# A change to a kernel

A Trainium2 kernel in raw Bass. Each change is traced through the code before it is run; then its result is given, and at the end why.

## The inputs

From the reference program:

~~~python
kernel_name = 'mk_gps_d2_gnn_r32_d03c0d'
~~~

The reference program's inputs, by name, type and shape:

~~~text
x: float32 [128, 768]
src: int32 [2048]
dst: int32 [2048]
edge_attr_256: float32 [2048, 256]
L0_gnn_Wn: float32 [768, 768]
L0_gnn_bn: float32 [768]
L0_gnn_We: float32 [768, 256]
L0_gnn_be: float32 [768]
L0_gnn_W1: float32 [3, 768, 1536]
L0_gnn_b1: float32 [3, 768]
L0_gnn_ln_g: float32 [3, 768]
L0_gnn_ln_b: float32 [3, 768]
L0_gnn_W2: float32 [3, 768, 768]
L0_gnn_b2: float32 [3, 768]
L0_gnn_Wqkv: float32 [2304, 768]
L0_gnn_bqkv: float32 [2304]
L0_gnn_Wo: float32 [768, 768]
L0_gnn_bo: float32 [768]
L0_mix_w_qkv: float32 [2304, 768]
L0_mix_w_proj: float32 [768, 768]
L0_mix_b_proj: float32 [768]
L0_ffn_router_w: float32 [4, 768]
L0_ffn_router_b: float32 [4]
L0_ffn_w1: float32 [4, 768, 1536]
L0_ffn_b1: float32 [4, 1536]
L0_ffn_w2: float32 [4, 1536, 768]
L0_ffn_b2: float32 [4, 768]
L0_ffn_ln_g: float32 [768]
L0_ffn_ln_b: float32 [768]
L1_gnn_W1: float32 [768, 768]
L1_gnn_att_src1: float32 [768]
L1_gnn_att_dst1: float32 [768]
L1_gnn_b1: float32 [768]
L1_gnn_W2: float32 [768, 768]
L1_gnn_att_src2: float32 [768]
L1_gnn_att_dst2: float32 [768]
L1_gnn_b2: float32 [768]
L1_mix_w_qkv: float32 [768, 2304]
L1_mix_w_proj: float32 [768, 768]
L1_mix_b_proj: float32 [768]
L1_ffn_router_w: float32 [768, 8]
L1_ffn_router_b: float32 [8]
L1_ffn_w1: float32 [8, 768, 64]
L1_ffn_w2: float32 [8, 768, 64]
L1_ffn_w3: float32 [8, 64, 768]
~~~

## The kernel

This version passes the check below. Parts that the changes do not touch are left out, as marked.

~~~python
import numpy as np
import concourse.bass as bass
from concourse import mybir
from contextlib import ExitStack
P = 128
D = 768
HALF = D // 2
KT = D // P
E_EDGES = 2048
ET = E_EDGES // P
DE = 256
L_GNN = 3
CH = KT * HALF
SLOTS = 8
H0, DH0 = 8, D // 8
HM, DM = 12, D // 12
TOP_K = 2
E_FFN, E_MOE, HID = 4, 8, 64
FH = E_MOE * HID
EPS = 1e-5
C_WN = 0
C_LOOP = 2
C_QKV = C_LOOP + 8 * L_GNN
C_MIXP = C_QKV + 6
C_WO = C_MIXP + 2
C_FFN = C_WO + 2
C_GAT1 = C_FFN + 8 * E_FFN
# ... lines 28 to 34 stand in the diff
QUARTERS = [(0, 0), (1, 0), (0, 1), (0, 2), (0, 3), (1, 1), (1, 2), (1, 3)]
B_BN, B_B1, B_B2, B_QKV, B_BO, B_MIX0, B_GAT2, B_MIX1 = 0, 1, 4, 7, 10, 11, 12, 13
N_BIAS = 14
K_ID, K_IOTA, K_ONE, K_AVG, K_EPS, K_W4, K_D4, K_W8, K_HALF = 0, 128, 256, 384, 512, 513, 517, 521, 529
N_CST = 530
G_G, G_B, G_GB1, G_RW0, G_RB0, G_RW1, G_RB1 = 0, 18, 36, 42, 66, 70, 118
N_COLS = 126
V_AS1, V_AD1, V_AS2, V_AD2, V_LG, V_LB = range(6)
def gps_kernel(nc, x, src, dst, edge, w_edge, be_row, chunks, moe_w, bias_rows, gate_b2, cols, vecs,
               cst, sel, out):
    f32, bf16, i32 = mybir.dt.float32, mybir.dt.bfloat16, mybir.dt.int32
    ALU, ACT, AX = mybir.AluOpType, mybir.ActivationFunctionType, mybir.AxisListType.X
    ctx = ExitStack()
    with ctx:
        sems = {}
        def S(name):
            if name not in sems:
                sems[name] = ctx.enter_context(nc.semaphore(name))
            return sems[name]
        def sb(name, shape, dt=f32):
            return ctx.enter_context(nc.sbuf_tensor(name, shape, dt))
        ring = sb("ring", [P, SLOTS, CH])
        early = sb("early", [P, 2, CH])
        moe = sb("moe", [P, 4 * CH])
        vec = sb("vec", [P, 6, D])
        X = sb("X", [P, D])
        nodes = sb("nodes", [P, D])
        nodT = sb("nodT", [P, KT, P])
        agg = sb("agg", [P, KT, P])
        ept = sb("ept", [P, 780])
        xnt = sb("xnt", [P, 780])
        zh = sb("zh", [P, 2, D])
        mix = sb("mix", [P, 3, D])
        blk = sb("blk", [P, 3072])
        con = sb("con", [P, N_CST])
        col = sb("col", [P, N_COLS])
        selb = sb("selb", [96, N_BIAS * P], bf16)
        btab = sb("btab", [96, 3 * D], bf16)
        b2f = sb("b2f", [E_FFN, D])
# ... lines 74 to 78 left out
        sd_b = sb("sd_b", [P, 2, ET], bf16)
        iota_b = sb("iota_b", [P, P], bf16)
        st = sb("st", [P, 2, 6])
        mv = sb("mv", [P, 2])
        std = sb("std", [P, 1])
        rstd = sb("rstd", [P, 1])
        sm = sb("sm", [P, 3, 16])
        rt = sb("rt", [P, 96])
# ... lines 87 to 96 stand in the diff
        xnT = xnt[:, 0:D].rearrange("p (k n) -> p k n", k=KT)
        eptT = ept[:, 0:D].rearrange("p (k n) -> p k n", k=KT)
        hT = zh[:, 1, :].rearrange("p (k n) -> p k n", k=KT)
# ... lines 100 to 102 left out
        ohb = moe[:, 4096:7168].bitcast(bf16).rearrange("p (a t n) -> p a t n", a=3, t=ET)
# ... lines 104 to 107 left out
        bsrc = early[0:96, 0, :]
        B = [ctx.enter_context(nc.psum_tensor(f"B{i}", [P, 512], f32)) for i in range(8)]
# ... lines 110 to 163 left out
        def _(pe):
            mm = nc.tensor.matmul
            def transposes(src_tiles, bank, rows=P):
                for i, t in enumerate(src_tiles):
                    last = nc.tensor.transpose(bank[0:rows, i * P:(i + 1) * P], t, ident)
                return last
            def tiles(row, half, n=3, w=P):
                return [row[:, (half * n + i) * w:(half * n + i + 1) * w] for i in range(n)]
# ... lines 172 to 177 stand in the diff
                        before[k]()
                    last = mm(bank[:, 0:HALF], lhsT[:, k, :], chunk[:, k * HALF:(k + 1) * HALF],
                              start=start and k == 0, stop=stop and k == KT - 1)
                return last
            def ring_unit(c, turn, bank, lhsT, **kw):
                pe.wait_ge(S(f"slot{c % SLOTS}"), 16 * (turn + 1))
                unit(bank, lhsT, ring[:, c % SLOTS, :], **kw).then_inc(S("units_done"), 1)
            pe.wait_ge(S("con_loaded"), 16)
# ... lines 186 to 194 stand in the diff
                bias(B[2 + h], B_BN, h, start=False, stop=True).then_inc(S("wn_done"), 1)
# ... lines 196 to 222 left out
            with pe.Fori(0, L_GNN) as l:
                for h in range(2):
                    pe.wait_ge(S("nodes_ready"), 2 * l + (h + 1))
                    transposes(tiles(nodes, h), B[6 + h]).then_inc(S("nodes_tr"), 1)
                for h in range(2):
                    pe.wait_ge(S(f"b{4 + h}_free"), l + 1)
                    for i in range(3):
                        f = 3 * h + i
# ... lines 231 to 237 stand in the diff
                    ring_unit(C_LOOP + h, l + (C_LOOP + h) // SLOTS, B[h], nodT, stop=False)
# ... lines 239 to 251 left out
                for h in range(2):
# ... lines 253 to 255 left out
                    ring_unit(c, l + c // SLOTS, B[2 + h], hT,
                              before={KT // 2: lambda: pe.wait_ge(S("hT1_saved"), l + 1)} if h == 0 else {})
                c = C_LOOP + 7
                ring_unit(c, l + c // SLOTS, B[5], xnT, start=True)
# ... lines 260 to 280 stand in the diff
            kT = blk[0:DH0, 1024:2048]
# ... lines 282 to 307 left out
            for h in range(2):
# ... lines 309 to 316 stand in the diff
                pe.wait_ge(S("probT_saved"), h + 1)
                for i in range(4):
                    o = 4 * h + i
# ... lines 320 to 349 stand in the diff
            def up(i):
                s, q = QUARTERS[i]
                bank = B[i % 4]
                if i >= 4:
                    pe.wait_ge(S("act_ready"), i - 3)
                if q == 0:
# ... lines 356 to 361 stand in the diff
                           .rearrange("p a n -> p (a n)"), start=k == 0, stop=False)
                    if s == 1:
                        last.then_inc(S("units_done"), E_FFN)
                else:
                    c = R_EXP + FFN_ORDER.index((s, q))
                    pe.wait_ge(S(f"slot{c % SLOTS}"), 16 * (c // SLOTS + 1))
                    unit(bank, nodT, ring[:, c % SLOTS, :], start=True, stop=False).then_inc(S("units_done"), 1)
                if i == 0:
                    pe.wait_ge(S("selx_ready"), 1)
                mm(bank[:, 0:HALF], selx[:, s * P:(s + 1) * P], btab[:, D + q * HALF:D + (q + 1) * HALF],
                   start=False, stop=True).then_inc(S("up_done"), 1)
            def turn(i):
                pe.wait_ge(S("act_ready"), i + 1)
                if i >= 2:
                    pe.wait_ge(S("heT_saved"), i - 1)
                transposes([act_s[:, i % 2, j * P:(j + 1) * P] for j in range(3)], B[4 + i % 2]).then_inc(S("act_tr"), 1)
            def down(s, g):
                for h in range(2):
                    c = R_EXP + FFN_ORDER.index((s, 4 + 2 * g + h))
                    pe.wait_ge(S("heT_saved"), QUARTERS.index((s, 2 * g + 1)) + 1)
                    ring_unit(c, c // SLOTS, B[6 + h], heT[s][:, 6 * g:6 * g + 6, :], stop=s == 1 and g == 1)
            pe.wait_ge(S("routed"), 1)
            mine = [pe.value_load(eidx[0:1, s:s + 1], min_val=0, max_val=E_FFN - 1) for s in range(TOP_K)]
            up(0)
            up(1)
# ... lines 387 to 421 stand in the diff
                pe.wait_ge(S("diag_ready"), g + 1)
                mm(bank[:, 0:P], con[:, K_ONE:K_ONE + P], blk[:, 0:P], start=True, stop=True).then_inc(S("spread_done"), 1)
            def alpha_turn(g, bank):
# ... lines 425 to 431 stand in the diff
            h1 = agg[:, :, :].rearrange("p k n -> p (k n)")
# ... lines 433 to 452 left out
            for h in range(2):
                for i in range(3):
                    g = 3 * h + i
# ... lines 456 to 463 stand in the diff
                    g = 3 * h + i
# ... lines 465 to 467 left out
            for h in range(2):
# ... lines 469 to 479 stand in the diff
                mm(B[h][:, 0:HALF], alT, h2[:, h * HALF:(h + 1) * HALF], start=False,
                   stop=True).then_inc(S("x3_done"), 1)
            for h in range(2):
                pe.wait_ge(S("xl3_ready"), h + 1)
                transposes(tiles(nodes, h), B[4 + h]).then_inc(S("xl3_tr"), 1)
# ... lines 485 to 495 left out
            pe.wait_ge(S("moe_h_ready"), 1)
# ... lines 497 to 502 stand in the diff
                    last = mm(B[h][:, 0:HALF], ept[:, k * P:(k + 1) * P], moe[:, o:o + HALF],
# ... lines 504 to 506 left out
        def _(act):
            A = nc.scalar.activation
            chain = [0]
            def link(ins):
                chain[0] += 1
                ins.then_inc(S("act_chain"), 1)
                act.wait_ge(S("act_chain"), chain[0])
# ... lines 514 to 516 left out
            def save(out_ap, in_ap, name):
                A(out_ap, in_ap, ACT.Copy).then_inc(S(name), 1)
            def h3(bank):
                return bank[:, 0:HALF]
            def flat(t, h):
                return t[:, 3 * h:3 * h + 3, :].rearrange("p k n -> p (k n)")
            act.wait_ge(S("first_set"), 1)
            A(std[:, :], mv[:, 1:2], ACT.Sqrt).then_inc(S("first_root"), 1)
# ... lines 525 to 531 stand in the diff
            save(eat.rearrange("p k n -> p (k n)"), B[4][:, 0:2 * P], "b4_free")
            act.wait_ge(S("ept_done"), 1)
            save(flat(eptT, 0), h3(B[0]), "ept_saved")
# ... lines 535 to 541 stand in the diff
                    last = A(hT[:, f, :], B[6][:, f * P:(f + 1) * P], ACT.Relu,
                             scale=col[:, bass.ds(l * KT + (G_G + f), 1)],
                             bias=col[:, bass.ds(l * KT + (G_B + f), 1)])
                last.then_inc(S("hT0_saved"), 1)
                act.wait_ge(S("units_done"), l * 8 + (C_LOOP + 5))
                A(mix[:, bass.ds(l, 1), 0:HALF].rearrange("p a n -> p (a n)"), h3(B[4]), ACT.Copy).then_inc(S("b4_free"), 1)
# ... lines 548 to 569 stand in the diff
                act.wait_ge(S("shifted"), h + 1)
                pr = blk[:, 2048 + 512 * h:2560 + 512 * h]
                A(pr, pr, ACT.Exp, scale=DH0 ** -0.5).then_inc(S("probs_ready"), 1)
            act.wait_ge(S("probs_tr"), 1)
            save(blk[:, 0:512], B[2][:, :], "probT_saved")
# ... lines 575 to 590 stand in the diff
                s = QUARTERS[i][0]
                act.wait_ge(S("up_done"), i + 1)
                if i >= 2:
# ... lines 594 to 603 stand in the diff
                act.wait_ge(S("act_tr"), i + 1)
                A(heT[s][:, q // 2, q % 2 * HALF:(q % 2 + 1) * HALF], h3(B[4 + i % 2]), ACT.Copy).then_inc(S("heT_saved"), 1)
# ... lines 606 to 611 left out
            turned(7)
# ... lines 613 to 619 stand in the diff
            save(flat(agg, 1), h3(B[1]), "h1_saved")
            act.wait_ge(S("gat_logit"), 1)
            A(blk[:, P:2 * P], blk[:, P:2 * P], ACT.Exp).then_inc(S("gat_exp"), 1)
# ... lines 623 to 625 left out
            for h in range(2):
                act.wait_ge(S("gat1_done"), h + 1)
                for i in range(3):
                    f = 3 * h + i
                    last = A(blk[:, 1024 + f * P:1024 + (f + 1) * P], B[6 + h][:, i * P:(i + 1) * P], ACT.Relu,
                             bias=col[:, G_GB1 + f:G_GB1 + f + 1])
                last.then_inc(S("g1T_saved"), 1)
            for h in range(2):
# ... lines 634 to 640 stand in the diff
                for o in range(2):
                    rows = slice(64 * o, 64 * o + 64)
# ... lines 643 to 655 left out
            save(blk[:, 2048 + HALF:2048 + D], h3(B[5]), "lin1T_saved")
# ... lines 657 to 662 stand in the diff
            A(z[:, 0:FH], B[2][:, :], ACT.Silu).then_inc(S("silu_ready"), 1)
            act.wait_ge(S("moe_h_tr"), 1)
            save(ept[:, 0:512], B[7][:, :], "moe_hT_saved")
# ... lines 666 to 676 stand in the diff
                return t[:, 0:HALF], t[:, HALF:D]
            def flat(t, h):
                return t[:, 3 * h:3 * h + 3, :].rearrange("p k n -> p (k n)")
            def stats(h, ap):
                link(V.bn_stats(st[:, h, :], ap))
            def spread_of(k):
                if in_loop[0]:
                    V.tensor_copy(rt[:, 64:65], st[:, 0, 0:1])
                V.bn_aggr(mv[:, :], st[:, :, :].rearrange("p a b -> p (a b)")).then_inc(S("var_ready"), 1)
                dve.wait_ge(S("std_ready"), k)
                link(V.reciprocal(rstd[:, :], std[:, :]))
            def norm(o, i):
                return V.tensor_scalar(o, i, mv[:, 0:1], rstd[:, 0:1], ALU.subtract, ALU.mult)
# ... lines 690 to 695 left out
            for h in range(2):
                norm(halves(xn)[h], halves(X)[h]).then_inc(S("xn_ready"), 1)
# ... lines 698 to 722 stand in the diff
            dve.wait_ge(S("adj_done"), 1)
# ... lines 724 to 729 left out
            V.tensor_copy(flat(eptT, 1), h3(B[1])).then_inc(S("ept_saved"), 1)
# ... lines 731 to 733 left out
            with dve.Fori(0, L_GNN) as l:
# ... lines 735 to 741 stand in the diff
                for h in range(2):
# ... lines 743 to 753 left out
                V.tensor_scalar(flat(hT, 1), flat(hT, 1), 0.0, None, ALU.max).then_inc(S("hT1_saved"), 1)
                for h in range(2):
                    dve.wait_ge(S("units_done"), l * 8 + (C_LOOP + 6 + h))
                    n = halves(nodes)[h]
                    V.tensor_tensor(n, h3(B[2 + h]), n, ALU.add).then_inc(S("nodes_ready"), 1)
# ... lines 759 to 767 stand in the diff
            mqk = mix[:, 0:2, :].rearrange("p a n -> p (a n)")
            V.tensor_scalar(ex, mqk, 0.0, None, ALU.min).then_inc(S("elu_min_ready"), 1)
            link(V.tensor_tensor(X[:, :], X[:, :], nodes[:, :], ALU.add))
# ... lines 771 to 783 stand in the diff
            def rep(ap, n):
                g = ap.shape[1]
                return ap.rearrange("p (g a) -> p g a", a=1).broadcast_to([P, g, n])
# ... lines 787 to 804 left out
            for h in range(2):
# ... lines 806 to 808 left out
                link(V.reciprocal(zr.rearrange("p (g a) -> p g a", a=1), lin[:, :, 64:65]))
# ... lines 810 to 851 stand in the diff
            link(V.tensor_reduce(own, tmp, AX, ALU.add))
            V.tensor_copy(selx[:, :].rearrange("p (s n) -> p s n", s=2),
                          own[0:96, :].rearrange("p (s a) -> p s a", a=1).broadcast_to([96, 2, P])).then_inc(S("selx_ready"), 1)
            link(V.tensor_tensor(rt[:, 76:78], own, gate[:, :], ALU.mult))
# ... lines 856 to 865 stand in the diff
            vv = agg[:, :, :].rearrange("p k n -> p (k n)")[:, 0:HALF]
# ... lines 867 to 869 left out
            for i, (s, q) in enumerate(QUARTERS):
# ... lines 871 to 879 left out
                V.scalar_tensor_tensor(act_s[:, i % 2, :], b[:, 1, :], par[:, 2, s:s + 1], rcp, ALU.mult,
# ... lines 881 to 901 stand in the diff
                                           op0=ALU.mult, op1=ALU.add, accum_out=ab[:, i:i + 1]).then_inc(S("dve_chain"), 1)
                    chain[0] += 1
                    dve.wait_ge(S("dve_chain"), chain[0])
                V.tensor_scalar(blk[:, 0:P], ident, ab[:, 0:1], None, ALU.mult).then_inc(S("diag_ready"), 1)
# ... lines 906 to 925 left out
            for h in range(2):
                dve.wait_ge(S("units_done"), R_L1 + 3 + h)
                V.tensor_copy(mix[:, 1, h * HALF:(h + 1) * HALF], h3(B[4 + h])).then_inc(S("mk1_saved"), 1)
            for h in range(2):
                dve.wait_ge(S("units_done"), R_L1 + 7 + h)
# ... lines 931 to 946 stand in the diff
            l8, w8, m8 = rt[:, 8:16], rt[:, 16:24], rt[:, 24:32]
            link(V.tensor_tensor(l8, B[6][:, 0:E_MOE], col[:, G_RB1:G_RB1 + E_MOE], ALU.add))
            link(V.tensor_reduce(rt[:, 50:51], l8, AX, ALU.max))
            V.tensor_scalar(rt[:, 32:40], l8, rt[:, 50:51], None, ALU.subtract).then_inc(S("moe_shift"), 1)
# ... lines 951 to 967 left out
        def _(pool):
            pool.wait_ge(S("b4_free"), L_GNN + 1)
            pool.wait_ge(S("b5_free"), L_GNN + 1)
            va = ept[:, :].rearrange("p (g n) -> p g n", n=65)
# ... lines 972 to 978 stand in the diff
            nc.gpsimd.memset(zh[:, 0, :], 0.0).then_inc(S("zh_clear"), 1)
def kernel(**inputs):
# ... lines 981 to 991 left out
    parts = [chunk(g["L0_gnn_Wn"].T)]
    wm = g["L0_mix_w_qkv"].T
# ... lines 994 to 1004 left out
    up = [rows(g[n].transpose(1, 0, 2).reshape(D, FH)) for n in ("L1_ffn_w1", "L1_ffn_w2")]
# ... lines 1006 to 1038 left out
    for name, a in f:
        a = _np.ascontiguousarray(a)
        arrays[f"in_{name}"] = a
        args.append(nc.dram_tensor(f"in_{name}", a.shape, _mybir.dt.from_np(a.dtype), kind="ExternalInput").ap())
    args.append(nc.dram_tensor("out_x", (P, D), _mybir.dt.float32, kind="ExternalOutput").ap())
# ... lines 1044 to 1046 left out
~~~

## The check

Each version is built for the chip and then run in the instruction-level simulator with its race detector on. The run must end, and the outputs must be finite and agree with the reference within bounds. A version can fail by a data race, a semaphore race, a deadlock, NaN or inf, wrong values, a read of memory that it has not written, or a refusal by the build. The simulator fills memory that was never written with NaN and refuses most reads of bytes that still belong to an earlier tile. The race detector takes semaphore waits and drains, with what follows from them, as order. Queue order serves between TensorE's matmuls and transposes, except in the row-tile case below; on another engine it does not order a compute instruction's write after an earlier compute instruction's read, whatever the distance. It also counts as data races, when nothing orders them, two engines on one PSUM bank and 32-partition quadrant, reads included; two matmuls from different row tiles of one tiling mode into one bank and quadrant; and two Pool instructions in which different Q7 cores both read or both write the same 16 partitions, the cores being counted from each operand's start partition. A wait on an engine's compute instruction covers its earlier compute instructions. Most reads of SBUF or PSUM bytes last written under another tensor's name are refused, padding included.

## Change 1, to the kernel above

~~~diff
--- before.py
+++ after.py
@@ -28,7 +28,7 @@
 C_L1 = C_GAT1 + 2
 N_CHUNKS = C_L1 + 10
 R_FFN = C_FFN
-FFN_ORDER = [(0, 1), (0, 2), (0, 3), (0, 4), (0, 5), (1, 1), (1, 2), (1, 3), (0, 6), (0, 7), (1, 4), (1, 5),
+FFN_ORDER = [(0, 1), (0, 2), (0, 3), (1, 1), (1, 2), (0, 4), (0, 5), (1, 3), (0, 6), (0, 7), (1, 4), (1, 5),
              (1, 6), (1, 7)]
 R_EXP = R_FFN + E_FFN
 R_L1 = R_EXP + len(FFN_ORDER)
@@ -87,10 +87,12 @@
         oh = sb("oh", [P, TOP_K, E_FFN])
         gate = sb("gate", [P, TOP_K])
         par = sb("par", [P, 3, TOP_K])
-        eidx = sb("eidx", [P, TOP_K], i32)
+        eidx = sb("eidx", [1, 8], mybir.dt.uint32)
         selx = sb("selx", [96, TOP_K * P], bf16)
         g4 = sb("g4", [E_FFN, P])
         ab = sb("ab", [P, 8])
+        pooled, choice0 = rt[:, 80:86], rt[0:1, 56:60]
+        lg8, top8 = rt[0:1, 8:16], rt[0:1, 16:24]
         half_c = con[:, K_EPS:K_EPS + 1]
         ident = con[:, K_ID:K_ID + P]
         iota = con[:, K_IOTA:K_IOTA + P]
@@ -172,6 +174,8 @@
             def bias(bank, row, half, start=True, stop=False):
                 return mm(bank[:, 0:HALF], selb[:, row * P:(row + 1) * P], btab[:, half * HALF:(half + 1) * HALF],
                           start=start, stop=stop)
+            def keep_x(bank, rows, h):
+                mm(bank[:, 0:HALF], ident, rows[:, h * HALF:(h + 1) * HALF], start=True, stop=False)
             def unit(bank, lhsT, chunk, start=False, stop=True, before={}):
                 for k in range(KT):
                     if k in before:
@@ -186,9 +190,10 @@
             for h in range(2):
                 pe.wait_ge(S("xn_ready"), h + 1)
                 transposes(tiles(xn, h), B[6 + h]).then_inc(S("xn_tr"), 1)
-            pe.wait_ge(S("xnT_saved"), 2)
-            for h in range(2):
-                ring_unit(h, 0, B[2 + h], xnT, start=True, stop=False)
+            pe.wait_ge(S("xnT0_saved"), 1)
+            for h in range(2):
+                ring_unit(h, 0, B[2 + h], xnT, start=True, stop=False,
+                          before={KT // 2: lambda: pe.wait_ge(S("xnT1_saved"), 1)} if h == 0 else {})
             pe.wait_ge(S("sel0_loaded"), 16)
             pe.wait_ge(S("btab_ready"), 2)
             for h in range(2):
@@ -231,7 +236,8 @@
                         last = mm(B[4 + h][:, i * P:(i + 1) * P], nodes[:, f * P:(f + 1) * P], apT[:, :],
                                   start=True, stop=True)
                     last.then_inc(S("agg_done"), 1)
-                pe.wait_ge(S("nodT_saved"), 2 * l + 2)
+                pe.wait_ge(S("nodT0_saved"), l + 1)
+                pe.wait_ge(S("nodT1_saved"), l + 1)
                 for h in range(2):
                     mm(B[h][:, 0:HALF], selb[:, bass.ds((l + B_B1) * P, P)], btab[:, h * HALF:(h + 1) * HALF],
                        start=True, stop=False)
@@ -260,21 +266,21 @@
             for h in range(2):
                 pe.wait_ge(S("nodes_ready"), 2 * L_GNN + h + 1)
                 transposes(tiles(nodes, h), B[6 + h]).then_inc(S("nodes_tr"), 1)
-            def qkv_unit(i, bank):
+            def qkv_unit(i, bank, **kw):
                 bias(bank, B_QKV + i // 2, i % 2)
-                ring_unit(C_QKV + i, (C_QKV + i) // SLOTS, bank, nodT)
-            pe.wait_ge(S("nodT_saved"), 2 * L_GNN + 2)
+                ring_unit(C_QKV + i, (C_QKV + i) // SLOTS, bank, nodT, **kw)
+            pe.wait_ge(S("nodT0_saved"), L_GNN + 1)
             for i in range(4):
-                qkv_unit(i, B[i])
+                qkv_unit(i, B[i], before={KT // 2: lambda: pe.wait_ge(S("nodT1_saved"), L_GNN + 1)} if i == 0 else {})
             q0, k0 = zh[:, 0, :], zh[:, 1, :]
             for h in range(2):
-                pe.wait_ge(S(f"q{h}_saved"), 1)
-                transposes(tiles(q0, h, 4, DH0), B[6 + h], DH0).then_inc(S(f"q{h}_tr"), 1)
+                pe.wait_ge(S(f"qk{h}_saved"), 1)
+                transposes(tiles(q0, h, 4, DH0), B[6 + h], DH0).then_inc(S("q_tr"), 1)
             pe.wait_ge(S("b4_free"), L_GNN + 1)
             qkv_unit(4, B[4])
             for h in range(2):
-                pe.wait_ge(S(f"k{h}_saved"), 1)
-                transposes(tiles(k0, h, 4, DH0), B[h], DH0).then_inc(S(f"k{h}_tr"), 1)
+                pe.wait_ge(S(f"qk{h}_saved"), 2)
+                transposes(tiles(k0, h, 4, DH0), B[h], DH0).then_inc(S("k_tr"), 1)
             pe.wait_ge(S("b5_free"), L_GNN + 1)
             qkv_unit(5, B[5])
             qT = blk[0:DH0, 0:1024]
@@ -309,8 +315,14 @@
                 pe.wait_ge(S("probs_ready"), h + 1)
                 transposes([probs[:, (4 * h + i) * P:(4 * h + i + 1) * P] for i in range(4)],
                            B[2 + h]).then_inc(S("probs_tr"), 1)
-            pe.wait_ge(S("lin_ready"), 2)
-            for h in range(2):
+            pe.wait_ge(S("v0_saved"), 1)
+            pe.wait_ge(S("v1_saved"), 1)
+            for h in range(2):
+                keep_x(B[4 + h], X, h)
+                bias(B[4 + h], B_BO, h, start=False)
+                bias(B[4 + h], B_MIX0, h, start=False)
+            for h in range(2):
+                pe.wait_ge(S("lin_ready"), h + 1)
                 transposes(tiles(zh[:, 0, :], h), B[h]).then_inc(S("lin_tr"), 1)
             v0 = agg[:, :, :].rearrange("p k n -> p (k n)")
             for h in range(2):
@@ -320,30 +332,30 @@
                     last = mm(B[6 + h][:, i * DH0:(i + 1) * DH0], probT[:, o * P:(o + 1) * P],
                               v0[:, o * DH0:(o + 1) * DH0], start=True, stop=True)
                 last.then_inc(S("attn_done"), 1)
-            pe.wait_ge(S("v_saved"), 2)
-            pe.wait_ge(S("linT_saved"), 2)
-            for h in range(2):
-                bias(B[4 + h], B_BO, h)
-                bias(B[4 + h], B_MIX0, h, start=False)
-                ring_unit(C_MIXP + h, (C_MIXP + h) // SLOTS, B[4 + h], hT, stop=False)
+            pe.wait_ge(S("linT0_saved"), 1)
+            for h in range(2):
+                ring_unit(C_MIXP + h, (C_MIXP + h) // SLOTS, B[4 + h], hT, stop=False,
+                          before={KT // 2: lambda: pe.wait_ge(S("linT1_saved"), 1)} if h == 0 else {})
             for h in range(2):
                 pe.wait_ge(S("attn_ready"), h + 1)
                 transposes(tiles(mix[:, 0, :], h), B[h]).then_inc(S("attn_tr"), 1)
             attnT = mix[:, 1, :].rearrange("p (k n) -> p k n", k=KT)
-            pe.wait_ge(S("attnT_saved"), 2)
-            for h in range(2):
-                ring_unit(C_WO + h, (C_WO + h) // SLOTS, B[4 + h], attnT)
+            pe.wait_ge(S("attnT0_saved"), 1)
+            for h in range(2):
+                ring_unit(C_WO + h, (C_WO + h) // SLOTS, B[4 + h], attnT,
+                          before={KT // 2: lambda: pe.wait_ge(S("attnT1_saved"), 1)} if h == 0 else {})
             for h in range(2):
                 pe.wait_ge(S("xl_ready"), h + 1)
                 transposes(tiles(nodes, h), B[6 + h]).then_inc(S("xl_tr"), 1)
             pe.wait_ge(S("cols_loaded"), 16)
-            pe.wait_ge(S("xlT_saved"), 2)
+            pe.wait_ge(S("pooled_ready"), 2)
             for k in range(KT):
-                last = mm(B[0][:, 0:E_FFN], nodT[:, k, :], col[:, G_RW0 + k * 4:G_RW0 + k * 4 + 4],
+                last = mm(B[0][0:1, 0:E_FFN], pooled[:, k:k + 1], col[:, G_RW0 + k * 4:G_RW0 + k * 4 + 4],
                           start=k == 0, stop=k == KT - 1)
             last.then_inc(S("logit_done"), 1)
-            pe.wait_ge(S("logit_saved"), 1)
-            mm(B[1][:, 0:E_FFN], con[:, K_AVG:K_AVG + P], rt[:, 0:4], start=True, stop=True).then_inc(S("mean_done"), 1)
+            pe.wait_ge(S("xlT_saved"), 2)
+            for h in range(2):
+                keep_x(B[6 + h], nodes, h)
             act_s = mix[:, 0, :].rearrange("p (b n) -> p b n", b=2)
             heT = [zh[:, :, :].rearrange("p a (k n) -> p (a k) n", n=P),
                    mix[:, 1:3, :].rearrange("p a (k n) -> p (a k) n", n=P)]
@@ -356,6 +368,10 @@
                     for e in range(E_FFN if s == 0 else 0):
                         pe.wait_ge(S(f"slot{(R_FFN + e) % SLOTS}"), 16 * ((R_FFN + e) // SLOTS + 1))
                     for k in range(KT):
+                        if i == 0 and k == 1:
+                            pe.wait_ge(S("choice_ready"), 1)
+                            mm(B[3][:, 0:4], con[0:1, K_ONE:K_ONE + P], choice0,
+                               start=True, stop=True).then_inc(S("choice_done"), 1)
                         last = mm(
                            bank[:, 0:HALF], nodT[:, k, :],
                            ring[:, bass.ds(mine[s] + R_FFN % SLOTS, 1), k * HALF:(k + 1) * HALF]
@@ -387,35 +403,37 @@
             pe.wait_ge(S("b2_loaded"), 16)
             pe.wait_ge(S("gates_ready"), 1)
             for h in range(2):
-                mm(B[6 + h][:, 0:HALF], g4[:, :], b2f[:, h * HALF:(h + 1) * HALF], start=True, stop=False)
+                mm(B[6 + h][:, 0:HALF], g4[:, :], b2f[:, h * HALF:(h + 1) * HALF], start=False, stop=False)
             up(2)
             turn(0)
             up(3)
             turn(1)
             up(4)
+            up(5)
             turn(2)
+            up(6)
+            turn(3)
             down(0, 0)
-            turn(3)
-            up(5)
             turn(4)
-            up(6)
+            up(7)
             turn(5)
-            up(7)
+            down(0, 1)
             turn(6)
-            down(0, 1)
             turn(7)
             down(1, 0)
             down(1, 1)
             for h in range(2):
                 pe.wait_ge(S("xn2_ready"), h + 1)
                 transposes(tiles(nodes, h), B[4 + h]).then_inc(S("xn2_tr"), 1)
-            pe.wait_ge(S("xn2T_saved"), 2)
             def l1(j, bank, lhsT, **kw):
                 c = R_L1 + j
                 ring_unit(c, c // SLOTS, bank, lhsT, **kw)
+            pe.wait_ge(S("xn2T0_saved"), 1)
             for h in range(2):
                 pe.wait_ge(S(f"early{h}_loaded"), 16)
-                unit(B[h], nodT, early[:, h, :], start=True).then_inc(S("gat_h1_done"), 1)
+                unit(B[h], nodT, early[:, h, :], start=True,
+                     before={KT // 2: lambda: pe.wait_ge(S("xn2T1_saved"), 1)} if h == 0 else {}
+                     ).then_inc(S("gat_h1_done"), 1)
             l1(0, B[2], nodT, start=True)
             l1(1, B[3], nodT, start=True)
             def spread(g, bank):
@@ -425,7 +443,6 @@
                 pe.wait_ge(S("alpha_ready"), g + 1)
                 nc.tensor.transpose(bank[:, 0:P], blk[:, P:2 * P], ident).then_inc(S("alpha_tr"), 1)
             spread(0, B[6])
-            pe.wait_ge(S("xn2T_saved"), 2)
             l1(2, B[4], nodT, start=True)
             alpha_turn(0, B[7])
             l1(3, B[5], nodT, start=True)
@@ -456,8 +473,13 @@
                     last = mm(B[4 + h][:, i * P:(i + 1) * P], mix[:, 1, g * P:(g + 1) * P],
                               mix[:, 2, g * P:(g + 1) * P], start=True, stop=True)
                 last.then_inc(S("kv1_done"), 1)
+            for h in range(2):
+                keep_x(B[h], X, h)
+                bias(B[h], B_GAT2, h, start=False)
+                bias(B[h], B_MIX1, h, start=False)
             spread(1, B[2])
-            pe.wait_ge(S("mq1T_saved"), 2)
+            pe.wait_ge(S("mq1T0_saved"), 1)
+            pe.wait_ge(S("mq1T1_saved"), 1)
             for h in range(2):
                 pe.wait_ge(S("kv1_saved"), h + 1)
                 for i in range(3):
@@ -469,11 +491,10 @@
                 pe.wait_ge(S("lin1_saved"), h + 1)
                 transposes(tiles(zh[:, 1, :], h), B[4 + h]).then_inc(S("lin1_tr"), 1)
             l1T = blk[:, 2048:2048 + D].rearrange("p (k n) -> p k n", k=KT)
-            pe.wait_ge(S("lin1T_saved"), 2)
-            for h in range(2):
-                bias(B[h], B_GAT2, h)
-                bias(B[h], B_MIX1, h, start=False)
-                l1(8 + h, B[h], l1T, stop=False)
+            pe.wait_ge(S("lin1T_saved"), 1)
+            for h in range(2):
+                l1(8 + h, B[h], l1T, stop=False,
+                   before={KT // 2: lambda: pe.wait_ge(S("lin1T_saved"), 2)} if h == 0 else {})
             alpha_turn(1, B[3])
             pe.wait_ge(S("alphaT_saved"), 2)
             for h in range(2):
@@ -497,6 +518,7 @@
             hm = agg[:, :, :].rearrange("p k n -> p (k n)")
             transposes([hm[:, i * P:(i + 1) * P] for i in range(4)], B[7]).then_inc(S("moe_h_tr"), 1)
             pe.wait_ge(S("moe_hT_saved"), 1)
+            pe.wait_ge(S("x_saved"), 4)
             for h in range(2):
                 for k in range(4):
                     o = 2 * KT * FH + k * D + h * HALF
@@ -525,7 +547,7 @@
             act.wait_ge(S("con_loaded"), 16)
             root(1)
             act.wait_ge(S("xn_tr"), 1)
-            save(flat(xnT, 0), h3(B[6]), "xnT_saved")
+            save(flat(xnT, 0), h3(B[6]), "xnT0_saved")
             act.wait_ge(S("onehot_dst_ready"), 1)
             save(ohd32, ohb[:, 1, :, :], "onehot32_ready")
             act.wait_ge(S("eat_done"), 1)
@@ -535,7 +557,7 @@
             act.wait_ge(S("cols_loaded"), 16)
             with act.Fori(0, L_GNN) as l:
                 act.wait_ge(S("nodes_tr"), 2 * l + 1)
-                save(flat(nodT, 0), h3(B[6]), "nodT_saved")
+                save(flat(nodT, 0), h3(B[6]), "nodT0_saved")
                 root(l + 2)
                 act.wait_ge(S("z_tr"), 2 * l + 1)
                 for f in range(3):
@@ -548,22 +570,22 @@
                 act.wait_ge(S("units_done"), l * 8 + (C_LOOP + 8))
                 A(mix[:, bass.ds(l, 1), HALF:D].rearrange("p a n -> p (a n)"), h3(B[5]), ACT.Copy).then_inc(S("b5_free"), 1)
             act.wait_ge(S("nodes_tr"), 2 * L_GNN + 1)
-            save(flat(nodT, 0), h3(B[6]), "nodT_saved")
+            save(flat(nodT, 0), h3(B[6]), "nodT0_saved")
             ex = early[:, 1, 0:2 * D]
             act.wait_ge(S("elu_min_ready"), 1)
             A(ex, ex, ACT.Exp).then_inc(S("elu_exp_ready"), 1)
             act.wait_ge(S("units_done"), C_QKV + 2)
-            save(zh[:, 0, HALF:D], h3(B[1]), "q1_saved")
-            act.wait_ge(S("q0_tr"), 1)
+            save(zh[:, 0, HALF:D], h3(B[1]), "qk1_saved")
+            act.wait_ge(S("q_tr"), 1)
             save(blk[0:DH0, 0:512], B[6][0:DH0, :], "q0T_saved")
             act.wait_ge(S("units_done"), C_QKV + 4)
-            save(zh[:, 1, HALF:D], h3(B[3]), "k1_saved")
-            act.wait_ge(S("k0_tr"), 1)
+            save(zh[:, 1, HALF:D], h3(B[3]), "qk1_saved")
+            act.wait_ge(S("k_tr"), 1)
             save(blk[0:DH0, 1024:1536], B[0][0:DH0, :], "k0T_saved")
-            act.wait_ge(S("k1_tr"), 1)
+            act.wait_ge(S("k_tr"), 2)
             save(blk[0:DH0, 1536:2048], B[1][0:DH0, :], "k1T_saved")
             act.wait_ge(S("units_done"), C_QKV + 6)
-            save(agg[:, 3:6, :].rearrange("p k n -> p (k n)"), h3(B[5]), "v_saved")
+            save(agg[:, 3:6, :].rearrange("p k n -> p (k n)"), h3(B[5]), "v1_saved")
             for h in range(2):
                 act.wait_ge(S("mq_tr"), h + 1)
                 save(flat(nodT, h), h3(B[6 + h]), "mqT_saved")
@@ -575,16 +597,17 @@
             act.wait_ge(S("probs_tr"), 2)
             save(blk[:, 512:1024], B[3][:, :], "probT_saved")
             act.wait_ge(S("lin_tr"), 1)
-            save(flat(hT, 0), h3(B[0]), "linT_saved")
+            save(flat(hT, 0), h3(B[0]), "linT0_saved")
             act.wait_ge(S("attn_tr"), 1)
-            save(mix[:, 1, 0:HALF], h3(B[0]), "attnT_saved")
+            save(mix[:, 1, 0:HALF], h3(B[0]), "attnT0_saved")
             root(5)
-            act.wait_ge(S("xl_tr"), 1)
-            save(flat(nodT, 0), h3(B[6]), "xlT_saved")
-            act.wait_ge(S("logit_done"), 1)
-            save(rt[:, 0:4], B[0][:, 0:E_FFN], "logit_saved")
+            for h in range(2):
+                act.wait_ge(S("pooled_ready"), h + 1)
+                save(flat(nodT, h), h3(B[6 + h]), "xlT_saved")
+            for h in range(2):
+                save(X[:, h * HALF:(h + 1) * HALF], h3(B[4 + h]), "x_saved")
             act.wait_ge(S("margin_ready"), 1)
-            A(rt[:, 5:6], rt[:, 4:5], ACT.Tanh, scale=0.5).then_inc(S("margin_tanh"), 1)
+            A(rt[0:1, 5:6], rt[0:1, 4:5], ACT.Tanh, scale=0.5).then_inc(S("margin_tanh"), 1)
             buf = blk[:, :].rearrange("p (b a n) -> p b a n", b=2, a=4)
             heT = [zh[:, :, :], mix[:, 1:3, :]]
             def quarter(i):
@@ -594,10 +617,8 @@
                     act.wait_ge(S("act_ready"), i - 1)
                 b = buf[:, i % 2]
                 A(b[:, 1, :], h3(B[i % 4]), ACT.Gelu)
-                A(b[:, 0, :], h3(B[i % 4]), ACT.Tanh, scale=0.5).then_inc(S("th_ready"), 1)
-                act.wait_ge(S("th_ready"), i + 1)
-                A(b[:, 2, :], b[:, 0, :], ACT.Copy, scale=-1.0, bias=1.0).then_inc(S("s_ready"), 1)
-                act.wait_ge(S("s_ready"), i + 1)
+                link(A(b[:, 0, :], h3(B[i % 4]), ACT.Tanh, scale=0.5))
+                link(A(b[:, 2, :], b[:, 0, :], ACT.Copy, scale=-1.0, bias=1.0))
                 A(b[:, 3, :], b[:, 2, :], ACT.Identity, scale=oh[:, s, 2:3], bias=oh[:, s, 1:2]).then_inc(S("soft_ready"), 1)
             def turned(i):
                 s, q = QUARTERS[i]
@@ -613,7 +634,7 @@
             root(6)
             root(7)
             act.wait_ge(S("xn2_tr"), 1)
-            save(flat(nodT, 0), h3(B[4]), "xn2T_saved")
+            save(flat(nodT, 0), h3(B[4]), "xn2T0_saved")
             act.wait_ge(S("gat_h1_done"), 1)
             save(flat(agg, 0), h3(B[0]), "h1_saved")
             act.wait_ge(S("gat_h1_done"), 2)
@@ -634,7 +655,7 @@
                 act.wait_ge(S("units_done"), R_L1 + 5 + h)
                 save(mix[:, 2, h * HALF:(h + 1) * HALF], h3(B[h]), "mv1_saved")
             act.wait_ge(S("mq1_tr"), 1)
-            save(flat(xnT, 0), h3(B[6]), "mq1T_saved")
+            save(flat(xnT, 0), h3(B[6]), "mq1T0_saved")
             act.wait_ge(S("zh_clear"), 1)
             for h in range(2):
                 act.wait_ge(S("kv1_done"), h + 1)
@@ -657,6 +678,8 @@
             root(8)
             act.wait_ge(S("xl3_tr"), 1)
             save(flat(nodT, 0), h3(B[4]), "xl3T_saved")
+            for h in range(2):
+                save(X[:, h * HALF:(h + 1) * HALF], h3(B[h]), "x_saved")
             act.wait_ge(S("moe_shift"), 1)
             A(rt[:, 40:48], rt[:, 32:40], ACT.Exp, accum_out=rt[:, 48:49]).then_inc(S("moe_exp"), 1)
             act.wait_ge(S("moe_up_done"), 1)
@@ -666,11 +689,15 @@
         @block.vector
         def _(dve):
             V = nc.vector
-            base, chain, in_loop = [0], [0], [False]
-            def link(ins):
+            base, chain, in_loop, parts = [0], [0], [False], [0]
+            def mark(ins):
                 chain[0] += 1
                 ins.then_inc(S("dve_chain"), 1)
-                dve.wait_ge(S("dve_chain"), base[0] + chain[0])
+                return base[0] + chain[0]
+            def need(count):
+                dve.wait_ge(S("dve_chain"), count)
+            def link(ins):
+                need(mark(ins))
             def h3(bank):
                 return bank[:, 0:HALF]
             def halves(t):
@@ -698,25 +725,28 @@
             dve.wait_ge(S("index_loaded"), 32)
             link(V.tensor_copy(sd_b[:, :, :], sd_i[:, :, :]))
             dve.wait_ge(S("xn_tr"), 2)
-            V.tensor_copy(flat(xnT, 1), h3(B[7])).then_inc(S("xnT_saved"), 1)
+            V.tensor_copy(flat(xnT, 1), h3(B[7])).then_inc(S("xnT1_saved"), 1)
             dve.wait_ge(S("con_loaded"), 16)
             link(V.tensor_copy(iota_b[:, :], iota))
-            for a, name in ((1, "onehot_dst_ready"), (0, "onehot_src_ready")):
-                V.tensor_tensor(ohb[:, a, :, :],
-                                iota_b[:, :].rearrange("p (a n) -> p a n", a=1).broadcast_to([P, ET, P]),
-                                sd_b[:, a, :].rearrange("p (t a) -> p t a", a=1).broadcast_to([P, ET, P]),
-                                ALU.is_equal).then_inc(S(name), 1)
+            for a in (1, 0):
+                onehot = V.tensor_tensor(ohb[:, a, :, :],
+                                         iota_b[:, :].rearrange("p (a n) -> p a n", a=1).broadcast_to([P, ET, P]),
+                                         sd_b[:, a, :].rearrange("p (t a) -> p t a", a=1).broadcast_to([P, ET, P]),
+                                         ALU.is_equal)
+                if a == 1:
+                    onehot.then_inc(S("onehot_dst_ready"), 1)
+            link(onehot)
             dve.wait_ge(S("onehot_dst_ready"), 1)
-            dve.wait_ge(S("onehot_src_ready"), 1)
             V.tensor_tensor(ohb[:, 2, :, :], ohb[:, 0, :, :], ohb[:, 1, :, :], ALU.add).then_inc(S("onehot_ready"), 1)
-            def split_rows(c, name):
+            def split_rows(c):
                 link(V.tensor_copy(btab[:, c], bsrc[:, c]))
-                for i, rows in enumerate((slice(0, 64), slice(0, 32))):
+                for rows in (slice(0, 64), slice(0, 32)):
                     link(V.tensor_tensor(bsrc[rows, c], bsrc[rows, c], btab[rows, c], ALU.subtract))
-                    V.tensor_copy(btab[rows, c], bsrc[rows, c]).then_inc(S(name), 1)
-                    dve.wait_ge(S(name), i + 1)
+                    V.tensor_copy(btab[rows, c], bsrc[rows, c]).then_inc(S("btab_ready"), 1)
+                    parts[0] += 1
+                    dve.wait_ge(S("btab_ready"), parts[0])
             dve.wait_ge(S("bias_loaded"), 16)
-            split_rows(slice(0, D), "btab_ready")
+            split_rows(slice(0, D))
             for h in range(2):
                 dve.wait_ge(S("wn_done"), h + 1)
                 V.tensor_copy(halves(nodes)[h], h3(B[2 + h])).then_inc(S("nodes_ready"), 1)
@@ -735,7 +765,7 @@
                 chain[0] = c0
                 base[0], in_loop[0] = l * per_layer, True
                 dve.wait_ge(S("nodes_tr"), 2 * l + 2)
-                V.tensor_copy(flat(nodT, 1), h3(B[7])).then_inc(S("nodT_saved"), 1)
+                V.tensor_copy(flat(nodT, 1), h3(B[7])).then_inc(S("nodT1_saved"), 1)
                 for h in range(2):
                     dve.wait_ge(S("agg_done"), 2 * l + (h + 1))
                     V.tensor_tensor(flat(agg, h), h3(B[4 + h]), flat(eptT, h), ALU.add).then_inc(S("agg_saved"), 1)
@@ -759,9 +789,9 @@
             assert chain[0] == c0 + per_layer
             base[0], chain[0], in_loop[0] = 0, c0 + per_layer * L_GNN, False
             dve.wait_ge(S("nodes_tr"), 2 * L_GNN + 2)
-            V.tensor_copy(flat(nodT, 1), h3(B[7])).then_inc(S("nodT_saved"), 1)
+            V.tensor_copy(flat(nodT, 1), h3(B[7])).then_inc(S("nodT1_saved"), 1)
             dve.wait_ge(S("bias2_loaded"), 16)
-            split_rows(slice(D, 3 * D), "btab2_ready")
+            split_rows(slice(D, 3 * D))
             dve.wait_ge(S("b4_free"), L_GNN + 1)
             dve.wait_ge(S("b5_free"), L_GNN + 1)
             ex = early[:, 1, 0:2 * D]
@@ -771,13 +801,13 @@
             dve.wait_ge(S("elu_exp_ready"), 1)
             V.scalar_tensor_tensor(mqk, mqk, 0.0, ex, ALU.max, ALU.add).then_inc(S("elu_ready"), 1)
             dve.wait_ge(S("units_done"), C_QKV + 1)
-            V.tensor_copy(zh[:, 0, 0:HALF], h3(B[0])).then_inc(S("q0_saved"), 1)
+            V.tensor_copy(zh[:, 0, 0:HALF], h3(B[0])).then_inc(S("qk0_saved"), 1)
             dve.wait_ge(S("units_done"), C_QKV + 3)
-            V.tensor_copy(zh[:, 1, 0:HALF], h3(B[2])).then_inc(S("k0_saved"), 1)
-            dve.wait_ge(S("q1_tr"), 1)
+            V.tensor_copy(zh[:, 1, 0:HALF], h3(B[2])).then_inc(S("qk0_saved"), 1)
+            dve.wait_ge(S("q_tr"), 2)
             V.tensor_copy(blk[0:DH0, 512:1024], B[7][0:DH0, :]).then_inc(S("q1T_saved"), 1)
             dve.wait_ge(S("units_done"), C_QKV + 5)
-            V.tensor_copy(flat(agg, 0), h3(B[4])).then_inc(S("v_saved"), 1)
+            V.tensor_copy(flat(agg, 0), h3(B[4])).then_inc(S("v0_saved"), 1)
             mxs, sums, rec = sm[:, 0, 0:H0], sm[:, 1, 0:H0], sm[:, 2, 0:H0]
             def g3(ap, n):
                 return ap.rearrange("p (g n) -> p g n", n=n)
@@ -810,42 +840,40 @@
                 V.tensor_tensor(g3(zh[:, 0, h * HALF:(h + 1) * HALF], 64), lin[:, :, 0:64], rep(zr, 64),
                                 ALU.mult).then_inc(S("lin_ready"), 1)
             dve.wait_ge(S("lin_tr"), 2)
-            V.tensor_copy(flat(hT, 1), h3(B[1])).then_inc(S("linT_saved"), 1)
+            V.tensor_copy(flat(hT, 1), h3(B[1])).then_inc(S("linT1_saved"), 1)
             for h in range(2):
                 dve.wait_ge(S("attn_done"), h + 1)
                 V.tensor_tensor(g3(mix[:, 0, h * HALF:(h + 1) * HALF], DH0), g3(h3(B[6 + h]), DH0),
                                 rep(rec[:, 4 * h:4 * h + 4], DH0), ALU.mult).then_inc(S("attn_ready"), 1)
             dve.wait_ge(S("attn_tr"), 2)
-            V.tensor_copy(mix[:, 1, HALF:D], h3(B[1])).then_inc(S("attnT_saved"), 1)
+            V.tensor_copy(mix[:, 1, HALF:D], h3(B[1])).then_inc(S("attnT1_saved"), 1)
             for h in range(2):
                 dve.wait_ge(S("units_done"), C_WO + 1 + h)
-                xh = halves(X)[h]
-                link(V.tensor_tensor(xh, h3(B[4 + h]), xh, ALU.add))
-                stats(h, xh)
+                stats(h, h3(B[4 + h]))
             spread_of(5)
             for h in range(2):
-                norm(halves(nodes)[h], halves(X)[h]).then_inc(S("xl_ready"), 1)
-            dve.wait_ge(S("xl_tr"), 2)
-            V.tensor_copy(flat(nodT, 1), h3(B[7])).then_inc(S("xlT_saved"), 1)
-            dve.wait_ge(S("mean_done"), 1)
-            lg, eq, wgt, l2, keep = rt[:, 8:12], rt[:, 12:16], rt[:, 16:20], rt[:, 20:24], rt[:, 24:28]
-            top, wm = rt[:, 28:30], rt[:, 30:32]
-            w4, d4 = con[:, K_W4:K_W4 + 4], con[:, K_D4:K_D4 + 4]
-            link(V.tensor_tensor(lg, B[1][:, 0:4], col[:, G_RB0:G_RB0 + 4], ALU.add))
-            for s, v in enumerate((lg, l2)):
-                link(V.tensor_reduce(top[:, s:s + 1], v, AX, ALU.max))
-                link(V.scalar_tensor_tensor(wgt, v, top[:, s:s + 1], w4, ALU.is_equal, ALU.mult))
-                link(V.tensor_reduce(wm[:, s:s + 1], wgt, AX, ALU.max))
-                link(V.tensor_scalar(oh[:, s, :], wgt, wm[:, s:s + 1], None, ALU.is_equal))
-                if s == 0:
-                    link(V.tensor_scalar(keep, oh[:, 0, :], -1.0, 1.0, ALU.mult, ALU.add))
-                    link(V.tensor_tensor(keep, lg, keep, ALU.mult))
-                    link(V.scalar_tensor_tensor(l2, oh[:, 0, :], -3e38, keep, ALU.mult, ALU.add))
-            V.tensor_scalar(eidx[:, :], wm, -1.0, float(E_FFN), ALU.mult, ALU.add).then_inc(S("routed"), 1)
-            V.tensor_tensor(rt[:, 4:5], top[:, 0:1], top[:, 1:2], ALU.subtract).then_inc(S("margin_ready"), 1)
+                norm(halves(nodes)[h], h3(B[4 + h])).then_inc(S("xl_ready"), 1)
+            link(V.memset(lg8, -3e38))
+            for h in range(2):
+                dve.wait_ge(S("xl_tr"), h + 1)
+                V.tensor_reduce(pooled[:, 3 * h:3 * h + 3], g3(h3(B[6 + h]), P), AX, ALU.add).then_inc(S("pooled_ready"), 1)
+            d4 = con[:, K_D4:K_D4 + 4]
+            dve.wait_ge(S("logit_done"), 1)
+            link(V.scalar_tensor_tensor(lg8[:, 0:E_FFN], B[0][0:1, 0:E_FFN], 1.0 / P, col[0:1, G_RB0:G_RB0 + E_FFN],
+                                        ALU.mult, ALU.add))
+            link(V.max(top8, lg8))
+            V.max_index(eidx[:, :], top8, lg8).then_inc(S("routed"), 1)
+            V.tensor_tensor(rt[0:1, 4:5], top8[:, 0:1], top8[:, 1:2], ALU.subtract).then_inc(S("margin_ready"), 1)
+            dve.wait_ge(S("routed"), 1)
+            V.tensor_copy(choice0[:, 0:2], eidx[:, 0:2])
             dve.wait_ge(S("margin_tanh"), 1)
-            V.tensor_scalar(gate[:, 0:1], rt[:, 5:6], 0.5, 0.5, ALU.mult, ALU.add)
-            link(V.tensor_scalar(gate[:, 1:2], rt[:, 5:6], -0.5, 0.5, ALU.mult, ALU.add))
+            V.tensor_scalar(choice0[:, 2:3], rt[0:1, 5:6], 0.5, 0.5, ALU.mult, ALU.add)
+            V.tensor_scalar(choice0[:, 3:4], rt[0:1, 5:6], -0.5, 0.5, ALU.mult, ALU.add).then_inc(S("choice_ready"), 1)
+            dve.wait_ge(S("choice_done"), 1)
+            V.tensor_copy(gate[:, :], B[3][:, 2:4])
+            link(V.tensor_copy(rt[:, 0:2], B[3][:, 0:2]))
+            link(V.tensor_tensor(oh[:, :, :], iota[:, 0:E_FFN].rearrange("p (a e) -> p a e", a=1)
+                                 .broadcast_to([P, TOP_K, E_FFN]), rep(rt[:, 0:2], E_FFN), ALU.is_equal))
             own = rt[:, 66:68]
             tmp = rt[:, 68:76].rearrange("p (s e) -> p s e", s=2)
             link(V.tensor_tensor(tmp, oh[:, :, :], d4.rearrange("p (a e) -> p a e", a=1).broadcast_to([P, 2, 4]), ALU.mult))
@@ -856,10 +884,10 @@
             link(V.tensor_reduce(rt[:, 78:79], rt[:, 76:78], AX, ALU.add))
             V.tensor_copy(g4[:, :], rt[0:E_FFN, 78:79].broadcast_to([E_FFN, P])).then_inc(S("gates_ready"), 1)
             silu, mish = oh[:, :, 1], oh[:, :, 2]
-            link(V.tensor_tensor(rt[:, 80:82], silu, mish, ALU.add))
+            link(V.tensor_tensor(rt[:, 86:88], silu, mish, ALU.add))
             link(V.tensor_scalar(par[:, 0, :], mish, 2.0, 1.0, ALU.mult, ALU.add))
-            link(V.tensor_tensor(par[:, 0, :], par[:, 0, :], rt[:, 80:82], ALU.add))
-            link(V.scalar_tensor_tensor(par[:, 1, :], rt[:, 80:82], -1.0, gate[:, :], ALU.mult, ALU.mult))
+            link(V.tensor_tensor(par[:, 0, :], par[:, 0, :], rt[:, 86:88], ALU.add))
+            link(V.scalar_tensor_tensor(par[:, 1, :], rt[:, 86:88], -1.0, gate[:, :], ALU.mult, ALU.mult))
             V.tensor_tensor(par[:, 2, :], par[:, 1, :], gate[:, :], ALU.add).then_inc(S("params_ready"), 1)
             dve.wait_ge(S("params_ready"), 1)
             buf = blk[:, :].rearrange("p (b a n) -> p b a n", b=2, a=4)
@@ -881,21 +909,29 @@
                                        ALU.add).then_inc(S("act_ready"), 1)
             for h in range(2):
                 dve.wait_ge(S("units_done"), R_L1 - 1 + h)
-                n = halves(nodes)[h]
-                link(V.tensor_tensor(n, h3(B[6 + h]), n, ALU.add))
-                stats(h, n)
-            spread_of(6)
+                stats(h, h3(B[6 + h]))
+            V.bn_aggr(mv[:, :], st[:, :, :].rearrange("p a b -> p (a b)")).then_inc(S("var_ready"), 1)
+            dve.wait_ge(S("var_ready"), 6)
+            scaled = []
+            for h in range(2):
+                scaled.append(mark(V.scalar_tensor_tensor(halves(nodes)[h], h3(B[6 + h]), mv[:, 0:1], halves(vec[:, V_LG, :])[h],
+                                                          ALU.subtract, ALU.mult)))
+            dve.wait_ge(S("std_ready"), 6)
+            link(V.reciprocal(rstd[:, :], std[:, :]))
             dve.wait_ge(S("xlb_ready"), 1)
-            link(V.scalar_tensor_tensor(nodes[:, :], nodes[:, :], mv[:, 0:1], vec[:, V_LG, :], ALU.subtract, ALU.mult))
+            x2 = []
             for h in range(2):
                 xh = halves(X)[h]
-                link(V.scalar_tensor_tensor(xh, halves(nodes)[h], rstd[:, 0:1], xh, ALU.mult, ALU.add))
-                stats(h, xh)
+                need(scaled[h])
+                x2.append(mark(V.scalar_tensor_tensor(xh, halves(nodes)[h], rstd[:, 0:1], xh, ALU.mult, ALU.add)))
+            for h in range(2):
+                need(x2[h])
+                stats(h, halves(X)[h])
             spread_of(7)
             for h in range(2):
                 norm(halves(nodes)[h], halves(X)[h]).then_inc(S("xn2_ready"), 1)
             dve.wait_ge(S("xn2_tr"), 2)
-            V.tensor_copy(flat(nodT, 1), h3(B[5])).then_inc(S("xn2T_saved"), 1)
+            V.tensor_copy(flat(nodT, 1), h3(B[5])).then_inc(S("xn2T1_saved"), 1)
             def attend(g, hsb, bank, before=None):
                 for i, v in enumerate((V_AS1 + 2 * g, V_AD1 + 2 * g)):
                     V.tensor_tensor_reduce(out=mvs, in0=hsb, in1=vec[:, v, :], scale=1.0, scalar=0.0,
@@ -931,16 +967,14 @@
                 link(V.tensor_copy(ept[:, h * HALF:(h + 1) * HALF], h3(B[2 + h])))
             def between():
                 dve.wait_ge(S("mq1_tr"), 2)
-                V.tensor_copy(flat(xnT, 1), h3(B[7])).then_inc(S("mq1T_saved"), 1)
+                V.tensor_copy(flat(xnT, 1), h3(B[7])).then_inc(S("mq1T1_saved"), 1)
             attend(1, ept[:, 0:D], B[2], between)
             for h in range(2):
                 dve.wait_ge(S("x3_done"), h + 1)
-                xh = halves(X)[h]
-                link(V.tensor_tensor(xh, h3(B[h]), xh, ALU.add))
-                stats(h, xh)
+                stats(h, h3(B[h]))
             spread_of(8)
             for h in range(2):
-                norm(halves(nodes)[h], halves(X)[h]).then_inc(S("xl3_ready"), 1)
+                norm(halves(nodes)[h], h3(B[h])).then_inc(S("xl3_ready"), 1)
             dve.wait_ge(S("xl3_tr"), 2)
             V.tensor_copy(flat(nodT, 1), h3(B[5])).then_inc(S("xl3T_saved"), 1)
             dve.wait_ge(S("route1_done"), 1)
@@ -972,7 +1006,7 @@
             nc.gpsimd.memset(va[:, :, 64:65], 1.0)
             nc.gpsimd.tensor_copy(va[:, :, 0:64], mix[:, 2, :].rearrange("p (g n) -> p g n", n=64)).then_inc(S("vaug_ready"), 1)
             nc.gpsimd.memset(xnt[:, :], 0.0).then_inc(S("kv_clear"), 1)
-            pool.wait_ge(S("xl_ready"), 2)
+            pool.wait_ge(S("x_saved"), 2)
             pool.wait_ge(S("vec_loaded"), 16)
             nc.gpsimd.tensor_tensor(X[:, :], X[:, :], vec[:, V_LB, :], ALU.add).then_inc(S("xlb_ready"), 1)
             pool.wait_ge(S("xn2_ready"), 2)
~~~

### Trace

1. Hunks, in order.
   - FFN_ORDER is permuted (ring chunk order).
   - eidx becomes [1,8] uint32. pooled, choice0, lg8 and top8 are views of rt.
   - keep_x: identity matmul with start=True.
   - xnT, nodT, linT, attnT, xn2T and mq1T semaphores are split into 0/1, with the second wait moved to k=3. q/k semaphores merge into qk0/qk1/q_tr/k_tr, and v into v0/v1.
   - X enters B4/B5 by keep_x, before the lin transposes.
   - The router uses pooled sums, B0 row 0, and a spread of choice0 into B3.
   - keep_x(nodes) goes into B6/B7. The up/turn/down order changes.
   - keep_x(X) goes into B0/B1 before spread(1).
   - ACT: save X from B4/B5, later from B0/B1 ("x_saved"). Gate chain uses link.
   - DVE: mark/need; btab_ready counts to 4; bn_stats and norm read PSUM directly; max/max_index routing; split layer-norm chain.
   - Pool waits x_saved 2 instead of xl_ready 2.

2. Half-split waits. `before={KT // 2: lambda: pe.wait_ge(S("xnT1_saved"), 1)} if h == 0` runs at k=3, ahead of the first read of tile 3. Tiles 0..2 come from ACT's xnT0_saved, tiles 3..5 from DVE's xnT1_saved. The h=1 unit follows on the same in-order queue. nodT0/nodT1 count l+1 per layer and L_GNN+1 = 4 after the loop, one increment per trip each. The others have the same shape.

3. Merged semaphores. qk0_saved gets only DVE increments: q0 gives 1, k0 gives 2. qk1_saved gets only ACT's. q_tr and k_tr are PE only. btab_ready goes 1,2 in the first split_rows and 3,4 in the second through parts[0]; PE waits 2, reached only by the first call. Any reader of the removed btab2_ready or onehot_src_ready would sit in left-out lines, and none is printed.

4. DVE chain. `need(mark(ins))` equals the old link. In the new block, scaled[0] and scaled[1] are marked, then link(reciprocal) waits past both. x2[0] is the lower count and x2[1] the next, on one in-order engine, so need(x2[0]) cannot be met by another writer. var_ready 6: spreads 1, then 2,3,4 in the loop, then 5, then this one. The count agrees. std is read after std_ready 6.

5. Does X reach B4 correctly? PE waits v0_saved and v1_saved. v0_saved is a DVE instruction after the linked X add, so X is final; B4 and B5 have been read out by those same saves. Then keep_x start=True, biases start=False, C_MIXP with stop=False, C_WO with stop. One group per bank remains. Whether the linear-attention products pass through B4/B5 in lines 282-307 is not printed.

6. Router. DVE reduces B6 then B7 (pooled_ready 1, 2). ACT's xlT saves wait pooled_ready h+1, so ACT reads each bank after DVE. The logit matmul has lhsT [128,1], rhs [128,4], output B0[0:1,0:4]; the 1/P is applied in lg8. lg8 is filled with -3e38 by a linked memset before columns 0..3 are written, so max over 8 sees no unwritten bytes. max_index writes eidx and routed; PE loads eidx[0:1,s] after routed. choice0 = rt 56..59 is written by DVE before choice_ready. B3 is read by DVE before gates_ready, and PE waits gates_ready before up(3) rewrites B3. rt 80..85 no longer clashes with the sum, moved to 86..87. No cycle: margin_tanh needs only DVE's margin_ready, and ACT's earlier x saves need pooled_ready 2.

7. First x_saved pair. ACT reads B4 and B5 after the loop that waited pooled_ready 2. On DVE, pooled_ready comes after both norms that read B4 and B5, with a linked memset between. So DVE's last reads of both banks precede ACT's. Pool waits x_saved 2 before its in-place add to X, and DVE waits xlb_ready. Closed.

8. FFN order. PE consumes up(2)=(0,1), up(3)=(0,2), up(4)=(0,3), up(5)=(1,1), up(6)=(1,2), down(0,0)=(0,4),(0,5), up(7)=(1,3), down(0,1)=(0,6),(0,7), then (1,4)..(1,7). This is FFN_ORDER exactly. down(0,0) needs heT_saved 3, after turn(2); up(7) needs act_ready 4. ACT's interleaving of quarter and turned is left out; nothing printed forms a cycle. B6/B7: keep_x start=True after xlT_saved 2, then g4 with start=False, so the residual stays.

9. Second x_saved pair. Is the order as good as in step 7? ACT runs `act.wait_ge(S("xl3_tr"), 1)`, `save(flat(nodT, 0), h3(B[4]), "xl3T_saved")`, then `save(X[:, h * HALF:(h + 1) * HALF], h3(B[h]), "x_saved")` for h=0 and h=1. DVE runs `norm(halves(nodes)[h], h3(B[h])).then_inc(S("xl3_ready"), 1)` for h=0 and h=1. PE's first transposes wait xl3_ready 1 and give xl3_tr 1.
   - For h=0: xl3_tr 1 implies xl3_ready 1, so norm 0 has finished with B0. Ordered.
   - For h=1: norm 1 reads B1 and raises xl3_ready to 2. ACT waits for neither xl3_ready 2 nor xl3_tr 2; the next ACT wait, moe_shift, comes after the saves. root(8) earlier concerns the variance, before the norms. Nothing orders ACT's read of B1 after DVE's read of B1.
   In the other direction DVE does not wait for x_saved either. The old norm read X from SBUF, and ACT did not touch B1 here, so the pair is new.

10. Does a read against a read count? The Trainium skill's PSUM page states that ScalarE-read with VectorE-read on one bank and quadrant raises PSUM_COLLISION, and the check counts reads included. Both accesses span all 128 partitions of B1, columns 0..383. The overlap is in all four quadrants.

11. Remaining places. PE's `pe.wait_ge(S("x_saved"), 4)` precedes the MoE writes to B0/B1, and the total of 4 is two pairs, so no hang. keep_x(B[h], X) follows the kv1 matmuls; the waits on mv1_saved before them are left out. X is written by ACT after PE's keep_x reads, ordered through x3_done and the first norm.

12. Weighing. Routing, ring order and semaphore counts close. The unordered pair on B1 in step 9 exists on every schedule by the wait structure, since the detector finds no wait or drain that leads from norm 1 to the second X save. The forecast is a data race on PSUM bank B1 between VectorE and ScalarE near the last layer norm.

Verdict before the run: it fails with a data race (chance of passing: 5 in 100).

### Result

The version failed with a data race.

~~~text
PsumBankConflict: PSUM bank conflict (core 0): Activation READ(B1) and the earlier DVE READ(B1) both use PSUM bank 1, partitions 0-31, and nothing orders them: the earlier instruction is DVE instruction #239 and engine Activation is only synchronized with DVE instructions through #238.
Prior Instruction I-2032 : DVE TensorScalarPtr out=[dt.float32@nodes_set+384:[[768, 128], [1, 384]]] in=[dt.float32@B1_set:[[512, 128], [1, 384]], dt.float32@mv_set:[[2, 128], [1, 1]], dt.float32@rstd_set:[[1, 128], [1, 1]]] op0=AluOpType.subtract reverse0=False op1=AluOpType.mult reverse1=False apply_transpose=False is_tensor_scalar_addr=False is_scalar_tensor_tensor=False is_tensor_tensor_scan=False negate_second_output=False  update:S[xl3_ready]++1
Current Instruction I-1539 : ACT Activation out=[dt.float32@X_set+384:[[768, 128], [1, 384]]] in=[dt.float32@B1_set:[[512, 128], [1, 384]], 0, 1, 0] func=ActivationFunctionType.Copy  update:S[x_saved]++1
~~~

## Trying a fix

Step 9 found it: DVE #239, the norm of half 1 that raises xl3_ready to 2, reads B1; ACT's second X save reads B1 too, synchronized only through #238. ACT must wait for xl3_ready 2. The first pair is already ordered through pooled_ready 2.

~~~diff
--- before.py
+++ after.py
@@ -679,4 +679,5 @@
             act.wait_ge(S("xl3_tr"), 1)
             save(flat(nodT, 0), h3(B[4]), "xl3T_saved")
+            act.wait_ge(S("xl3_ready"), 2)
             for h in range(2):
                 save(X[:, h * HALF:(h + 1) * HALF], h3(B[h]), "x_saved")
~~~

The wait covers both DVE norms before either second-pair save, so B0 and B1 are each read in order. No cycle arises: the norms need std_ready from root(8), which ACT has already issued, and nothing from x_saved. No count changes. PE still waits for x_saved 4 before it rewrites B0 and B1. The remaining risk is a later fault in the final MoE lines, partly left out, that the race hid. Chance of passing: 90 in 100.

The patched version passed the check.

The run confirms that the added wait orders both second-pair saves after VectorE's norms and that no later fault was hidden; the patched version was not run on a chip. The patch cures the fault and keeps the whole change. It asks slightly more than B0 needs: the h=0 save now also waits for norm 1.

## Why change 1 failed

The deciding rule is the check's: two engines on one PSUM bank and 32-partition quadrant conflict when nothing orders them, reads included. Before the change, `norm(halves(nodes)[h], halves(X)[h])` read X in SBUF, and the printed code had no ScalarE save of B1 there.

The Trainium skill's PSUM page agrees for the chip: if the two reads overlap in time, the chip raises PSUM_COLLISION and the reads can return wrong data.

The trace in hindsight. The forecast was right. Step 9 decided it, by following xl3_tr 1 back to xl3_ready 1 and no further. Step 10 supplied the read-against-read rule.

Steps 1 and 2 overstate the split waits: nodT inside the layer loop and mq1T are split, but PE waits for both halves up front and not at k=3, which is the safe side.

Step 5 left open whether lines 282-307 use B4 and B5, step 8 left ACT's order of quarter and turned open, and step 11 left the mv1_saved waits open. The patched version differs from the failing one only by the added wait, so its pass settles these doubts for the simulator.

To carry over. When a change makes an engine read a PSUM bank directly that another engine also accesses in the same quadrant, check that one of the two is ordered after the other by a wait that covers the other's access to that very bank, and not only an earlier instruction, since the Trainium skill counts ScalarE and VectorE reads of one bank and quadrant at the same time as a collision.
